# A change to a kernel

A Trainium2 kernel in raw Bass. Each change is traced through the code before it is run; then its result is given, and at the end why.

## The inputs

From the reference program:

~~~python
kernel_name = 'mk_prb_d1_jaxref_r8_15db8b'
_drawn_inputs = setup_inputs
def setup_inputs(seed: int=0):
    np.random.seed(seed)
    _w = jnp.asarray
    def _L0_attn_setup():
        import jax, jax.numpy as jnp
        import numpy as np
        B, S, D, H = (4, 256, 128, 16)
        DK = D // H
        def apply_rope(x, pos, inv_freq):
            sincos = pos[:, :, None].astype(jnp.float32) * inv_freq
            sin = jnp.repeat(jnp.sin(sincos), 2, axis=-1)[:, None]
            cos = jnp.repeat(jnp.cos(sincos), 2, axis=-1)[:, None]
            x_rot = jnp.stack([-x[..., 1::2], x[..., ::2]], axis=-1).reshape(x.shape)
            return x * cos + x_rot * sin
        key = jax.random.key(seed)
        ks = jax.random.split(key, 5)
        scale = 1.0 / np.sqrt(D)
        x = jax.random.normal(ks[0], (B, S, D), dtype=jnp.float32)
        W_q = jax.random.normal(ks[1], (D, D), dtype=jnp.float32) * scale
        W_k = jax.random.normal(ks[2], (D, D), dtype=jnp.float32) * scale
        W_v = jax.random.normal(ks[3], (D, D), dtype=jnp.float32) * scale
        W_o = jax.random.normal(ks[4], (D, D), dtype=jnp.float32) * scale
        return {'x': x, 'W_q': W_q, 'W_k': W_k, 'W_v': W_v, 'W_o': W_o}
    _L0_attn_in = _L0_attn_setup()
    def _L0_ffn_setup():
        import jax, jax.numpy as jnp
        import numpy as np
        E, K, D, F = (8, 2, 128, 512)
        EPS = 1e-06
        B, S = (2, 128)
        key = jax.random.key(seed)
        ks = jax.random.split(key, 6)
        s_in = 1.0 / np.sqrt(D)
        s_mid = 1.0 / np.sqrt(F)
        return {'x': jax.random.normal(ks[0], (B, S, D), dtype=jnp.float32), 'Wg': jax.random.normal(ks[1], (D, E), dtype=jnp.float32) * s_in, 'gamma': jnp.ones((E, D), dtype=jnp.float32), 'beta': jnp.zeros((E, D), dtype=jnp.float32), 'W1': jax.random.normal(ks[2], (E, D, F), dtype=jnp.float32) * s_in, 'b1': jnp.zeros((E, F), dtype=jnp.float32), 'W2': jax.random.normal(ks[3], (E, F, D), dtype=jnp.float32) * s_mid, 'b2': jnp.zeros((E, D), dtype=jnp.float32)}
    _L0_ffn_in = _L0_ffn_setup()
    _d = {'L0_attn_x': _L0_attn_in['x'], 'L0_attn_W_q': _L0_attn_in['W_q'], 'L0_attn_W_k': _L0_attn_in['W_k'], 'L0_attn_W_v': _L0_attn_in['W_v'], 'L0_attn_W_o': _L0_attn_in['W_o'], 'L0_ffn_Wg': _L0_ffn_in['Wg'], 'L0_ffn_gamma': _L0_ffn_in['gamma'], 'L0_ffn_beta': _L0_ffn_in['beta'], 'L0_ffn_W1': _L0_ffn_in['W1'], 'L0_ffn_b1': _L0_ffn_in['b1'], 'L0_ffn_W2': _L0_ffn_in['W2'], 'L0_ffn_b2': _L0_ffn_in['b2']}
    _x0 = _d['L0_attn_x']
    _d['L0_attn_x'] = jax.random.normal(jax.random.fold_in(jax.random.key(seed), 1), (4, 1024, 128), dtype=_x0.dtype)
    del _x0
    return _d
def setup_inputs(seed=0):
    import zlib
    import numpy as np
    out = dict(_drawn_inputs(seed))
    spreads = {'L0_ffn_gamma': (1.0, 0.2),
     'L0_ffn_beta': (0.0, 0.316),
     'L0_ffn_b1': (0.0, 0.319),
     'L0_ffn_b2': (0.0, 0.1)}
    factors = {}
    for name, (base, spread) in spreads.items():
        noise = np.random.default_rng([zlib.crc32(name.encode()), seed]).standard_normal(out[name].shape)
        drawn = base * np.exp(spread * noise) if base else spread * noise
        out[name] = jnp.asarray(drawn.astype(out[name].dtype))
    for name, factor in factors.items():
        out[name] = (out[name] * factor).astype(out[name].dtype)
    return out
~~~

## The kernel

This version passes the check below. Parts that the changes do not touch are left out, as marked.

~~~python
import math
from contextlib import ExitStack
import numpy as np
import concourse.bass as bass
from concourse import mybir
F32 = mybir.dt.float32
F32R = mybir.dt.float32r
BF16 = mybir.dt.bfloat16
I32 = mybir.dt.int32
U32 = mybir.dt.uint32
ALU = mybir.AluOpType
ACT = mybir.ActivationFunctionType
AX = mybir.AxisListType
P = 128
B, S, D = 4, 1024, 128
H, DK = 16, 8
E, F = 8, 512
T = B * S // P
TB = S // P
CH = 512
KB = S // P
FC = F // P
VW = DK + 1
QUADS = H // 4 * B
PER_QUAD = 2 * KB
PER_BATCH = 4 * PER_QUAD
STEPS = B * PER_BATCH
UNITS = 4
COPIES = 4
HIGH_BITS = -4096
ROPE_ORDER = ((0, 0), (0, 1), (1, 1), (1, 0))
SLOT_TILES = 72
TILE_BUFFERS = 4
SCATTER_LAG = TILE_BUFFERS + 2
NAME_FROM = 5
FIRST_ROW = 2 * TB * NAME_FROM
GROUP = 8
GROUPS = 2 * T // GROUP
W_LEN = F + F + FC + 2 + D
W2_AT, B1_AT, GA_AT, BE_AT, B2_AT = F, 2 * F, 2 * F + FC, 2 * F + FC + 1, 2 * F + FC + 2
LATE_E = 4
SCALE = 1.0 / math.sqrt(DK)
SAFE = 60.0
WO_AT, COLUMNS_AT = 3, 5
TURN_AT = {6: (1, 0), 7: (1, 1), 9: (2, 0), 11: (2, 1), 13: (3, 0), 15: (3, 1)}
VALUES_AT = {7 + k: (1 + k // 4, k % 4) for k in range(4 * (B - 1))}
TOP_AT = {4: 0, 11: 1, 15: 2, 19: 3}
XH_AT = 18
ROUTE_AT, RANKS_AT, PLACE_AT, SLOTS_AT = 20, 21, 23, 24
MARK_AT = {25 + 2 * g: g for g in range(GROUPS)}
INVERT_AT = {28 + 2 * g: g for g in range(GROUPS)}
TOKENS_AT = 43
PLAIN_AT = {PER_BATCH * b + 42 + 2 * r: (b + 1, r) for b in range(B - 1) for r in range(4)}
ROTATED_AT = {n + 1: piece for n, piece in PLAIN_AT.items()}
SQUARE_AT = {n + 3: piece for n, piece in PLAIN_AT.items()}
NORM_AT = {n + 5: piece for n, piece in PLAIN_AT.items()}
FLAG_AT = {PER_BATCH * b + 56: b + 1 for b in range(B - 1)}
BRANCH_AT = 60
PROJECT_AT = {PER_BATCH * (b + 1) + 3 + 2 * h: (b, h) for b in range(B - 1) for h in range(2)}
PROJECT_AT[STEPS - 4] = (B - 1, 0)
LOAD_AT, MERGE_FROM = 224, 232
MERGE_AT = {MERGE_FROM + 5 * b: b for b in range(B)}
FFN_FROM, DENSE_TILES = 50, 0
FREE_STEPS = [n for n in range(FFN_FROM, STEPS) if n not in PLAIN_AT and n not in ROTATED_AT
              and n not in PROJECT_AT]
FIRST, SECOND, WEIGHTS_AT = {}, {}, {}
used = 0
for t in range(SLOT_TILES):
    FIRST[FREE_STEPS[used]] = t
    used += t < SLOT_TILES - DENSE_TILES
    SECOND[FREE_STEPS[used]] = t - 1
    WEIGHTS_AT[FREE_STEPS[used]] = t + 2
    used += 1
SECOND[FREE_STEPS[used]] = SLOT_TILES - 1
SECOND = {n: t for n, t in SECOND.items() if t >= 0}
WEIGHTS_AT = {n: t for n, t in WEIGHTS_AT.items() if t < SLOT_TILES}
def bank_uses():
    count, use = [0, 0], {}
    def take(k, *piece):
        count[k] += 1
        use[piece] = count[k]
    take(0, "turn", 0, 0)
    take(1, "turn", 0, 1)
    take(0, "norm", 0)
    take(0, "bound", 0)
    for n in range(STEPS):
        if n == WO_AT:
            take(0, "wo")
        if n == COLUMNS_AT:
            take(1, "rows")
        if n in TURN_AT:
            take(0, "turn", *TURN_AT[n])
        if n in VALUES_AT:
            take(1, "values", *VALUES_AT[n])
        if n == RANKS_AT:
            take(1, "ranks")
        if n == min(INVERT_AT):
            take(1, "tokens")
        if n in PLAIN_AT:
            take(0, "plain", *PLAIN_AT[n])
        if n in ROTATED_AT:
            take(1, "rotated", *ROTATED_AT[n])
        if n in NORM_AT:
            take(0, "norm", *NORM_AT[n])
        if n in FLAG_AT:
            take(0, "bound", FLAG_AT[n])
        if n in PROJECT_AT:
            take(0, "out", *PROJECT_AT[n])
        if n == FFN_FROM - 1:
            take(1, "tile", 0)
        if n in FIRST:
            if FIRST[n] + 1 < SLOT_TILES:
                take(1, "tile", FIRST[n] + 1)
            take(0, "one", FIRST[n])
        if n in SECOND:
            take(1, "two", SECOND[n])
    take(0, "out", B - 1, 1)
    return use
USE = bank_uses()
def build(nc, x_d, wq_d, wk_d, wv_d, wo_d, wg_d, gamma_d, beta_d, w1_d, b1_d, w2_d, b2_d, cos_d, sin_d, const_d,
          out_d):
    ctx = ExitStack()
    with ctx:
        def sb(name, shape, dt=F32):
            return ctx.enter_context(nc.sbuf_tensor(name, shape, dt))
        def sem(name):
            return ctx.enter_context(nc.semaphore(name))
        xh_d = nc.dram_tensor("normed", [T * P, D], F32, kind="Internal").ap()
        y_d = nc.dram_tensor("token_out", [FIRST_ROW + 2 * T * P, D], F32, kind="Internal").ap()
# ... lines 130 to 138 left out
        xn_flat = xn[:, :, :].rearrange("p t d -> p (t d)")
# ... lines 140 to 156 left out
        turned = [sb(f"turned{k}", [P, CH]) for k in range(2)]
# ... lines 158 to 160 left out
        ident, before = const[:, 0:P], const[:, P:2 * P]
# ... lines 162 to 165 left out
        wr = sb("wr", [P, 4, D])
# ... lines 167 to 175 left out
        oT = sb("oT", [P, 2 * CH])
        stats = sb("stats", [P, T, 6])
        mv = sb("mv", [P, T, 2])
        small = sb("small", [P, 15, T])
# ... lines 180 to 190 left out
            "p (v c) -> p v c", v=2) for k in range(4))
        name_i = name_i.bitcast(I32)
        token = sb("token", [P, 2, SLOT_TILES], U32)
        owner_f = sb("owner_f", [1, 2, SLOT_TILES + 2])
        owner = sb("owner", [1, SLOT_TILES + 2], I32)
        head_of = sb("head_of", [P, 2 * H], BF16)
        square = oT[:, :].bitcast(BF16).rearrange("p (r c) -> p r c", r=4)
        norms = sb("norms", [P, 1])
        norm_b = sb("norm_b", [1, 3, H])
        flag_f = sb("flag_f", [1, B + 1])
        flag = sb("flag", [1, B], I32)
        shift = sb("shift", [P, S])
        mx = sb("mx", [P, 4 * TB])
        mrow = sb("mrow", [4 * TB, 3, P])
        sc = [ctx.enter_context(nc.psum_tensor(f"sc{k}", [P, 2 * CH], F32)) for k in range(2)]
        acc = [ctx.enter_context(nc.psum_tensor(f"acc{k}", [P, CH], F32)) for k in range(2)]
        bank = [ctx.enter_context(nc.psum_tensor(f"bank{k}", [P, CH], F32)) for k in range(2)]
# ... lines 208 to 218 left out
        bank_full = [sem(f"bank_full{k}") for k in range(2)]
        bank_taken = [sem(f"bank_taken{k}") for k in range(2)]
        sum_ok, sq_ok, flag_ok, table_in, head_ok = (
            sem(n) for n in ("sum_ok", "sq_ok", "flag_ok", "table_in", "head_ok"))
# ... lines 223 to 227 left out
        base_ok, w_ok, merged, out_ok = (sem(n) for n in ("base_ok", "w_ok", "merged", "out_ok"))
# ... lines 229 to 234 left out
        def wait(eng, s, value):
            if value > 0:
                eng.wait_ge(s, value)
        def body_steps(b):
            return range(PER_BATCH * b - 1, PER_BATCH * (b + 1) - 1)
# ... lines 240 to 248 left out
            def load_stack(q, cols, landed):
                g = q % 4
                for s in range(2):
                    for c in range(COPIES):
                        part = c // 2 if s == 0 else c % 2
                        sp.dma_start(stack[q % 2][s][c:P:COPIES, cols], hl[32 * g:32 * g + 32, s, part, cols]
                                     ).then_inc(landed, 16)
# ... lines 256 to 268 left out
            def load_outputs():
                sp.wait_ge(w_ok, SLOT_TILES)
                for k in range(TILE_BUFFERS):
                    sp.wait_ge(y_out[k], 16 * SLOT_TILES // TILE_BUFFERS)
                for b in range(B):
                    at = FIRST_ROW + 2 * S * b
                    sp.dma_start(y_in[b], y_d[at:at + 2 * S, :].rearrange("(p c) d -> p (c d)", p=P)
                                 ).then_inc(y_home[b], 16)
            def store_max(q):
                b = q // 4
                sp.wait_ge(m_split[b], q % 4 + 1)
                for j in range(4):
                    for i in range(2):
                        sp.dma_start(shift[32 * j + i:32 * j + i + 1, :].rearrange("o (q c) -> o q c", c=P),
                                     mrow[TB * j:TB * (j + 1), 1 + i, :]).then_inc(m_in[b], 16)
# ... lines 284 to 311 left out
        def _(pool):
            nc.gpsimd.memset(v9[:, :, :, :, DK:VW].rearrange("p b k h o -> p (b k h) o"), 1.0).then_inc(v_one, 1)
            for r in range(4):
                c, s = ROPE_ORDER[r]
                at = slice(c * CH, (c + 1) * CH)
                pool.wait_ge(high_ok, r + 1)
                nc.gpsimd.tensor_tensor(hl[:, s, 1, at], turned[r % 2][:, :], hl[:, s, 0, at], ALU.subtract
                                        ).then_inc(low_ok, 1)
            nc.gpsimd.memset(shift[:, :], 0.0).then_inc(shift_zero, 1)
            pool.wait_ge(wo_in, 16)
            nc.gpsimd.tensor_copy(wo_by_head[:, :].rearrange("o (j g d) -> o j g d", j=4, g=4),
                                  wr[:, 3, :].rearrange("o (g j d) -> o j g d", g=4, j=4)).then_inc(wo_sorted, 1)
            pool.wait_ge(ln_ok, 2)
            for t in range(TB, T):
                nc.gpsimd.tensor_scalar(xn[:, t, :], x[:, t, :], small[:, 6, t:t + 1], small[:, 8, t:t + 1],
                                        ALU.mult, ALU.add).then_inc(xn_pool, 1)
            pool.wait_ge(xh_scale, 1)
            for t in range(T):
                if t % 4 == 0:
                    b, h = t // TB, t // 4 % 2
                    pool.wait_ge(bank_taken[1 if t == 4 else 0], USE["turn", b, h])
                nc.gpsimd.tensor_scalar(xn[:, t, :], xn[:, t, :], small[:, 7, t:t + 1], None, ALU.mult
                                        ).then_inc(xh_ok, 1)
            pool.wait_ge(ws_ok, 1)
            for t in range(T):
                nc.gpsimd.tensor_scalar(x[:, t, :], x[:, t, :], small[:, 13, t:t + 1], small[:, 14, t:t + 1],
                                        ALU.mult, ALU.add).then_inc(base_ok, 1)
            pool.wait_ge(xh_out, 16 * B)
            pool.wait_ge(token_ok, 1)
            pool.wait_ge(owner_ok, 1)
            for t in range(SLOT_TILES + SCATTER_LAG):
                if t < SLOT_TILES:
                    if t >= TILE_BUFFERS:
                        pool.wait_ge(bank_taken[1], USE["tile", t - TILE_BUFFERS])
                    pool.indirect_dma_start(out=xt[t % TILE_BUFFERS], out_offset=None, in_=xh_d[:, :],
                                            in_offset=bass.IndirectOffsetOnAxis(ap=token[:, 0, t:t + 1], axis=0)
                                            ).then_inc(xt_in[t % TILE_BUFFERS], 16)
                if t >= SCATTER_LAG:
                    done = t - SCATTER_LAG
                    pool.wait_ge(bank_taken[1], USE["two", done])
                    pool.indirect_dma_start(out=y_d[:, :], in_=ys[done % TILE_BUFFERS], in_offset=None,
                                            out_offset=bass.IndirectOffsetOnAxis(ap=token[:, 1, done:done + 1], axis=0)
                                            ).then_inc(y_out[done % TILE_BUFFERS], 16)
        @block.tensor
        def _(pe):
            def enter_bank(k, *piece):
                wait(pe, bank_taken[k], USE[piece] - 1)
            pe.wait_ge(const_in, 16)
            pe.wait_ge(wqk_in, 32)
# ... lines 361 to 363 left out
            pe.wait_ge(wv_in, 16)
            nc.tensor.transpose(acc[1][:, 0:D], wr[:, 2, :], ident).then_inc(wv_tr, 1)
            def turn(b, h):
                if b == 0:
                    pe.wait_ge((xn_dve, xn_act)[h], 4)
                else:
                    pe.wait_ge(xn_pool, TB * (b - 1) + 4 * (h + 1))
                k = h if b == 0 else 0
                enter_bank(k, "turn", b, h)
                for u in range(4):
                    last = nc.tensor.transpose(bank[k][:, u * P:(u + 1) * P], xn[:, TB * b + 4 * h + u, :], ident)
                last.then_inc(bank_full[k], 1)
            def xnT_is_there(b, h):
                pe.wait_ge(bank_taken[1 if (b, h) == (0, 1) else 0], USE["turn", b, h])
            def values_of(dst, b, m):
                for u in range(2):
                    t = TB * b + 2 * m + u
                    last = nc.tensor.matmul(dst[:, u * (D + E):(u + 1) * (D + E)], xnT[:, t * P:(t + 1) * P],
                                            wvg[:, :], start=True, stop=True)
                return last
            def values(b, m):
                xnT_is_there(b, m // 2)
                enter_bank(1, "values", b, m)
                values_of(bank[1], b, m).then_inc(bank_full[1], 1)
            def project_qk(dst, b, c, k):
                return nc.tensor.matmul(dst, wT[:, k, :], xnT[:, b * S + c * CH:b * S + (c + 1) * CH], start=True,
                                        stop=True)
            def plain(b, r):
                c, s = ROPE_ORDER[r]
                enter_bank(0, "plain", b, r)
                project_qk(bank[0][:, :], b, c, 2 * s).then_inc(bank_full[0], 1)
            def rotated_too(b, r):
                c, s = ROPE_ORDER[r]
                enter_bank(1, "rotated", b, r)
                project_qk(bank[1][:, :], b, c, 2 * s + 1).then_inc(bank_full[1], 1)
            def head_norm(b, r):
                c, s = ROPE_ORDER[r]
                j = 32 * (2 * s + c)
                pe.wait_ge(sq_ok, 4 * b + r + 1)
                return nc.tensor.matmul(bank[0][j:j + 32, :], head_of[:, :], square[:, r, :], start=True, stop=True)
            def check_bound(b):
                enter_bank(0, "bound", b)
                nc.tensor.transpose(bank[0][0:1, 0:P], norms[:, :], ident).then_inc(bank_full[0], 1)
            turn(0, 0)
            turn(0, 1)
            pe.wait_ge(wT_ok, 6)
            for r in range(4):
                c, s = ROPE_ORDER[r]
                xnT_is_there(0, c)
                wait(pe, rope_out, r - 1)
                wait(pe, sq_ok, r - 1)
                for k in range(2):
                    last = project_qk(sc[r % 2][:, k * CH:(k + 1) * CH], 0, c, 2 * s + k)
                last.then_inc(proj, 1)
            pe.wait_ge(head_ok, 1)
            enter_bank(0, "norm", 0)
            for r in range(4):
                last = head_norm(0, r)
            last.then_inc(bank_full[0], 1)
            pe.wait_ge(wvg_ok, 1)
            pe.wait_ge(gate_in, 16)
            for m in range(2):
                values_of(acc[m % 2], 0, m).then_inc(v_mm, 1)
            check_bound(0)
            for m in range(2, 4):
# ... lines 429 to 444 left out
            def maxima(q):
# ... lines 446 to 450 left out
                for n in range(4 * TB):
                    j, t = n // TB, n % TB
                    wait(pe, m_red[b], 4 * TB * base + n - 1)
                    for half in range(2):
                        last = nc.tensor.matmul(sc[n % 2][:, half * CH:(half + 1) * CH],
# ... lines 456 to 462 left out
            def weigh(n):
                qh, kb = n // KB, n % KB
                b, g = qh // 8, qh // 2 % 4
                if kb == 0:
                    wait(pe, acc_out, qh - 1)
                pe.wait_ge(e_ok, 2 * n + 2)
                for j in range(4):
                    last = nc.tensor.matmul(acc[qh % 2][32 * j:32 * j + VW, :], v9[:, b, kb, 4 * g + j, :],
                                            ring[:, (2 * n + j // 2) % UNITS, j % 2, :],
                                            start=(kb == 0), stop=(kb == KB - 1))
                last.then_inc(pv_mm, 1)
            def turn_wo():
                pe.wait_ge(wo_sorted, 1)
                enter_bank(0, "wo")
                nc.tensor.transpose(bank[0][:, 0:D], wo_by_head[:, :], ident).then_inc(bank_full[0], 1)
            def turn_rows():
                pe.wait_ge(rows_in, 48)
                enter_bank(1, "rows")
                nc.tensor.transpose(bank[1][:, 0:48], rows[0:48, :], ident[0:48, 0:48]).then_inc(bank_full[1], 1)
            def ranks():
                pe.wait_ge(pick_ok, 1)
                enter_bank(1, "ranks")
                nc.tensor.matmul(bank[1][:, 0:T * E], before, cnt[:, 0, :, :], start=True, stop=True)
                nc.tensor.matmul(bank[1][:, T * E:2 * T * E], ones[:, :], cnt[:, 0, :, :], start=True, stop=True
                                 ).then_inc(bank_full[1], 1)
            def invert(g):
                pe.wait_ge(mark_ok, g + 1)
                if g == 0:
                    enter_bank(1, "tokens")
                for i in range(GROUP):
                    last = nc.tensor.matmul(bank[1][:, 0:2 * SLOT_TILES], place_mark[g % 2][:, i, :],
                                            named[g % 2][:, i, :, :].rearrange("p v c -> p (v c)"),
                                            start=(g == 0 and i == 0), stop=(g == GROUPS - 1 and i == GROUP - 1))
                last.then_inc(mark_mm if g < GROUPS - 1 else bank_full[1], 1)
            def tile_in(t):
                pe.wait_ge(xt_in[t % TILE_BUFFERS], 16 * (t // TILE_BUFFERS + 1))
                enter_bank(1, "tile", t)
                nc.tensor.transpose(bank[1][:, 0:P], xt[t % TILE_BUFFERS], ident).then_inc(bank_full[1], 1)
            def layer_one(t):
                pe.wait_ge(w_ok, t + 1)
                pe.wait_ge(bank_taken[1], USE["tile", t])
                enter_bank(0, "one", t)
                for c in range(FC):
                    last = nc.tensor.matmul(bank[0][:, c * P:(c + 1) * P], w_tile[t % 3][:, c * P:(c + 1) * P],
                                            xsT[t % 2], start=True, stop=True)
                last.then_inc(bank_full[0], 1)
            def layer_two(t):
                pe.wait_ge(bank_taken[0], USE["one", t])
                enter_bank(1, "two", t)
                for c in range(FC):
                    last = nc.tensor.matmul(bank[1][:, 0:D], hT[t % 2][:, c, :],
                                            w_tile[t % 3][:, W2_AT + c * D:W2_AT + (c + 1) * D],
                                            start=(c == 0), stop=(c == FC - 1))
                last.then_inc(bank_full[1], 1)
            def project_out(b, h):
                pe.wait_ge(oT_ok, 2 * b + h + 1)
                enter_bank(0, "out", b, h)
                for i in range(4):
                    last = nc.tensor.matmul(bank[0][:, i * D:(i + 1) * D],
                                            oT[:, h * CH + i * P:h * CH + (i + 1) * P], woT[:, :], start=True,
                                            stop=True)
                last.then_inc(bank_full[0], 1)
            def aside(n):
                if n == WO_AT:
# ... lines 527 to 535 left out
                if n in INVERT_AT:
                    invert(INVERT_AT[n])
                if n in PLAIN_AT:
                    plain(*PLAIN_AT[n])
                if n in ROTATED_AT:
                    rotated_too(*ROTATED_AT[n])
                if n in NORM_AT:
                    enter_bank(0, "norm", *NORM_AT[n])
                    head_norm(*NORM_AT[n]).then_inc(bank_full[0], 1)
                if n in FLAG_AT:
                    check_bound(FLAG_AT[n])
                if n in PROJECT_AT:
                    project_out(*PROJECT_AT[n])
                if n == FFN_FROM - 1:
                    tile_in(0)
                if n in FIRST:
                    if FIRST[n] + 1 < SLOT_TILES:
                        tile_in(FIRST[n] + 1)
                    layer_one(FIRST[n])
                if n in SECOND:
                    layer_two(SECOND[n])
            def attend(b, slow):
                following = None
                for n in body_steps(b):
                    q = (n + 1) // PER_QUAD
                    if n + 1 == 0:
                        pe.wait_ge(first_in, 16 * 2 * COPIES)
                        if slow:
                            pe.wait_ge(stack_in[0], 16 * 2 * COPIES)
                    elif n + 1 == 4:
                        pe.wait_ge(stack_in[0], 16 * 2 * COPIES)
                    elif (n + 1) % PER_QUAD == 0:
                        pe.wait_ge(stack_in[q % 2], 16 * 2 * COPIES * (q // 2 + 1))
                    if slow and (n + 1) % PER_QUAD == 0:
                        maxima(q)
                    for u in range(2):
                        wait(pe, e_ok, 2 * n + u + 1)
                        scores(n + 1, u, slow)
                    if n == 0:
                        pe.wait_ge(v_act, 8)
                        pe.wait_ge(v_one, 1)
                        pe.wait_ge(acc_clear, 2)
                    if n >= 0:
                        if n % PER_BATCH == 0 and n > 0:
                            pe.wait_ge(v_ok, 4 * (n // PER_BATCH))
                        weigh(n)
                        aside(n)
                    if not slow and n == PER_BATCH * b + BRANCH_AT and b + 1 < B:
                        following = flag_of(b + 1)
                return following
            def flag_of(b):
                pe.wait_ge(flag_ok, b + 1)
                return pe.value_load(flag[0:1, b:b + 1], min_val=0, max_val=1)
            def batches(b, fast):
                with pe.If(fast == 1):
                    following = attend(b, False)
                    if b + 1 < B:
                        batches(b + 1, following)
                with pe.Else():
                    for later in range(b, B):
                        attend(later, True)
# ... lines 597 to 600 left out
        def _(act):
            act.dma_start(const[:, :], const_d).then_inc(const_in, 16)
            for k, w in enumerate((wq_d, wk_d)):
                act.dma_start(wr[:, k, :], w).then_inc(wqk_in, 16)
            act.dma_start(cos[:, :], cos_d).then_inc(rope_in, 16)
            act.dma_start(sin[:, :], sin_d).then_inc(rope_in, 16)
            act.wait_ge(const_in, 16)
            nc.scalar.activation(small[:, 1, 0:1], ident[:, 0:1], ACT.Exp).then_inc(table_in, 1)
            act.wait_ge(wqk_tr, 1)
            ps = acc[0][:, 0:2 * D].rearrange("p (k d) -> p k d", k=2)
# ... lines 611 to 619 left out
            for t in range(4, TB):
                nc.scalar.activation(xn[:, t, :], x[:, t, :], ACT.Identity, scale=small[:, 6, t:t + 1],
                                     bias=small[:, 8, t:t + 1]).then_inc(xn_act, 1)
            act.wait_ge(bank_full[1], USE["turn", 0, 1])
            nc.scalar.copy(xnT[:, CH:2 * CH], bank[1][:, :]).then_inc(bank_taken[1], 1)
            for r in range(4):
                act.wait_ge(proj, r + 1)
                nc.scalar.activation(square[:, r, :], sc[r % 2][:, 0:CH], ACT.Square).then_inc(sq_ok, 1)
            for m in range(4):
                act.wait_ge(v_mm, m + 1)
                src = acc[m % 2][:, 0:2 * (D + E)].rearrange("p (t c) -> p t c", t=2)
                nc.scalar.copy(v9[:, 0, 2 * m:2 * m + 2, :, 0:DK],
                               src[:, :, 0:D].rearrange("p t (h d) -> p t h d", h=H)).then_inc(v_act, 1)
                nc.scalar.copy(score[:, 2 * m:2 * m + 2, :], src[:, :, D:D + E]).then_inc(v_act, 1)
            act.wait_ge(table_in, 1)
            for n in range(STEPS):
                for u in range(2):
                    act.wait_ge(s_mm, 2 * n + u + 1)
                    nc.scalar.activation(ring[:, (2 * n + u) % UNITS, :, :],
                                         sc[u][:, :].rearrange("p (h c) -> p h c", h=2),
                                         ACT.Exp, scale=SCALE).then_inc(e_ok, 1)
                if n in SQUARE_AT:
                    b, r = SQUARE_AT[n]
                    act.wait_ge(sum_ok, 4 * (b - 1) + r + 1)
                    nc.scalar.activation(square[:, r, :], turned[r % 2][:, :], ACT.Square).then_inc(sq_ok, 1)
                if n == RANKS_AT:
                    act.wait_ge(gap_ok, 1)
                    nc.scalar.activation(small[:, 1, :], small[:, 0, :], ACT.Exp).then_inc(gate_exp, 1)
        @block.vector
        def _(v):
            chain = [0]
            def link(ins):
                chain[0] += 1
                ins.then_inc(dve, 1)
                v.wait_ge(dve, chain[0])
            def bank_is_full(k, *piece):
                v.wait_ge(bank_full[k], USE[piece])
            nc.vector.memset(ones[:, :], 1.0).then_inc(ones_ok, 1)
            v.wait_ge(const_in, 16)
            nc.vector.tensor_copy(head_of[:, :], head_row).then_inc(head_ok, 1)
            def rsqrt(src, dst, ts, done=None):
                val, tmp, half = small[:, src, ts], small[:, 10, ts], small[:, 12, ts]
# ... lines 662 to 674 left out
            def moments(b):
                v.wait_ge(x_in[b], 16)
                for t in range(TB * b, TB * (b + 1)):
                    last = nc.vector.bn_stats(stats[:, t, :], x[:, t, :])
                link(last)
                for t in range(TB * b, TB * (b + 1)):
                    last = nc.vector.bn_aggr(mv[:, t, :], stats[:, t, :])
                link(last)
            def factors(ts):
                link(nc.vector.tensor_scalar(small[:, 9, ts], mv[:, ts, 1], 1e-5, None, ALU.add))
                rsqrt(9, 6, ts)
                nc.vector.scalar_tensor_tensor(out=small[:, 8, ts], in0=mv[:, ts, 0], scalar=-1.0,
                                               in1=small[:, 6, ts], op0=ALU.mult, op1=ALU.mult).then_inc(ln_ok, 1)
            def split_high(r):
                c, s = ROPE_ORDER[r]
                at = slice(c * CH, (c + 1) * CH)
                return nc.vector.tensor_scalar(hl[:, s, 0, at].bitcast(I32), turned[r % 2][:, :].bitcast(I32),
                                               HIGH_BITS, None, ALU.bitwise_and)
            def bound(b):
                bank_is_full(0, "norm", b)
                nc.vector.reduce_max(norms[:, :], bank[0][:, :], AX.X).then_inc(bank_taken[0], 1)
            def part_bound(b, r):
                c, s = ROPE_ORDER[r]
                j = 32 * (2 * s + c)
                bank_is_full(0, "norm", b, r)
                nc.vector.reduce_max(norms[j:j + 32, :], bank[0][j:j + 32, :], AX.X).then_inc(bank_taken[0], 1)
            def decide(b):
                bank_is_full(0, "bound", b)
                of_rows = bank[0][0:1, 0:P].rearrange("o (s c h) -> o s c h", s=2, c=2)
                for k in range(2):
                    last = nc.vector.reduce_max(norm_b[:, k, :], of_rows[:, k, :, 0:H].rearrange("o c h -> o h c"), AX.X)
                last.then_inc(bank_taken[0], 1)
                v.wait_ge(bank_taken[0], USE["bound", b])
                link(nc.vector.tensor_tensor(norm_b[:, 2, :], norm_b[:, 0, :], norm_b[:, 1, :], ALU.mult))
                link(nc.vector.reduce_max(flag_f[:, B:B + 1], norm_b[:, 2, :], AX.X))
                if b == 0:
                    link(nc.vector.tensor_scalar(flag_f[:, 0:1], flag_f[:, B:B + 1], (SAFE / SCALE) ** 2, None,
                                                 ALU.is_le))
                else:
                    link(nc.vector.scalar_tensor_tensor(out=flag_f[:, b:b + 1], in0=flag_f[:, B:B + 1],
                                                        scalar=(SAFE / SCALE) ** 2, in1=flag_f[:, b - 1:b],
                                                        op0=ALU.is_le, op1=ALU.mult))
                nc.vector.tensor_copy(flag[:, b:b + 1], flag_f[:, b:b + 1]).then_inc(flag_ok, 1)
# ... lines 718 to 720 left out
            for t in range(4):
                nc.vector.tensor_scalar(xn[:, t, :], x[:, t, :], small[:, 6, t:t + 1], small[:, 8, t:t + 1],
                                        ALU.mult, ALU.add).then_inc(xn_dve, 1)
            bank_is_full(0, "turn", 0, 0)
            nc.vector.tensor_copy(xnT[:, 0:CH], bank[0][:, :]).then_inc(bank_taken[0], 1)
            v.wait_ge(rope_in, 32)
            for r in range(4):
# ... lines 728 to 731 left out
                nc.vector.tensor_tensor(rotated[:, :], sc[r % 2][:, CH:2 * CH], sin[:, at], ALU.mult)
                v.wait_ge(sq_ok, r + 1)
                nc.vector.tensor_tensor(turned[r % 2][:, :], sc[r % 2][:, 0:CH], cos[:, at], ALU.mult
                                        ).then_inc(rope_out, 1)
# ... lines 736 to 780 left out
            def take_wo():
                bank_is_full(0, "wo")
                nc.vector.tensor_copy(woT[:, :], bank[0][:, 0:D]).then_inc(bank_taken[0], 1)
            def take_rows():
                bank_is_full(1, "rows")
                nc.vector.tensor_copy(w_all[:, :, B1_AT:B1_AT + FC],
                                      bank[1][:, 0:32].rearrange("p (e c) -> p e c", e=E))
                nc.vector.tensor_copy(w_all[:, :, GA_AT], bank[1][:, 32:40])
                nc.vector.tensor_copy(w_all[:, :, BE_AT], bank[1][:, 40:48]).then_inc(bank_taken[1], 1)
            def take_turned(b, h):
                bank_is_full(0, "turn", b, h)
                at = b * S + h * CH
                nc.vector.tensor_copy(xnT[:, at:at + CH], bank[0][:, :]).then_inc(bank_taken[0], 1)
            def take_values(b, m):
                t = TB * b + 2 * m
                bank_is_full(1, "values", b, m)
                src = bank[1][:, 0:2 * (D + E)].rearrange("p (t c) -> p t c", t=2)
                nc.vector.tensor_copy(v9[:, b, 2 * m:2 * m + 2, :, 0:DK],
                                      src[:, :, 0:D].rearrange("p t (h d) -> p t h d", h=H)).then_inc(v_ok, 1)
                nc.vector.tensor_copy(score[:, t:t + 2, :], src[:, :, D:D + E]).then_inc(bank_taken[1], 1)
            def tops(b):
                if b > 0:
                    v.wait_ge(bank_taken[1], USE["values", b, 3])
                for t in range(TB * b, TB * (b + 1)):
                    last = nc.vector.max(top[:, t, :], score[:, t, :])
                link(last)
                for t in range(TB * b, TB * (b + 1)):
                    last = nc.vector.max_index(topi[:, t, :], top[:, t, :], score[:, t, :])
                link(last)
            def route():
                nc.vector.tensor_tensor(small[:, 0, :], top[:, :, 1], top[:, :, 0], ALU.subtract).then_inc(gap_ok, 1)
                link(nc.vector.tensor_copy(topf[:, :, :], topi[:, :, 0:2]))
                for k in range(2):
                    link(nc.vector.tensor_tensor(pick[:, k, :, :], iota_e.unsqueeze(1).to_broadcast([P, T, E]),
                                                 topf[:, :, k:k + 1].to_broadcast([P, T, E]), ALU.is_equal))
                nc.vector.tensor_tensor(cnt[:, 0, :, :], pick[:, 0, :, :], pick[:, 1, :, :], ALU.add
                                        ).then_inc(pick_ok, 1)
            def take_ranks():
                bank_is_full(1, "ranks")
                nc.vector.tensor_copy(rank[:, :, :, :], bank[1][:, :].rearrange("p (a t e) -> p a t e", a=2, e=E)
                                      ).then_inc(bank_taken[1], 1)
            def gates():
                v.wait_ge(gate_exp, 1)
                e, w1, w2, ws = small[:, 1, :], small[:, 2, :], small[:, 3, :], small[:, 4, :]
                link(nc.vector.tensor_scalar(w2, e, 1.0, None, ALU.add))
                link(nc.vector.reciprocal(w1, w2))
                link(nc.vector.tensor_tensor(w2, e, w1, ALU.mult))
                link(nc.vector.tensor_tensor(ws, w1, w2, ALU.add))
                link(nc.vector.tensor_tensor(small[:, 11, :], ws, small[:, 6, :], ALU.mult))
                nc.vector.tensor_tensor(small[:, 14, :], ws, small[:, 8, :], ALU.mult)
                nc.vector.tensor_scalar(small[:, 13, :], small[:, 11, :], 1.0, None, ALU.add).then_inc(ws_ok, 1)
# ... lines 832 to 873 left out
            def halves_of_slots():
                v.wait_ge(slot_ok, 2)
                both = slot[:, :, :].rearrange("p k t -> p (k t)").bitcast(I32)
                nc.vector.tensor_scalar(slot_i[:, 0, :], both, 7, None, ALU.arith_shift_right)
                link(nc.vector.tensor_scalar(slot_i[:, 1, :], both, P - 1, None, ALU.bitwise_and))
                link(nc.vector.tensor_copy(slot_hl[:, :, :], slot_i[:, :, :]))
# ... lines 880 to 894 left out
            def tokens():
# ... lines 896 to 913 left out
                nc.vector.scalar_tensor_tensor(out=token[:, 1, :], in0=row, scalar=float(2 * TB), in1=half_f[:, 1, :],
                                               op0=ALU.mult, op1=ALU.add).then_inc(token_ok, 1)
            def take_plain(b, r):
                c = ROPE_ORDER[r][0]
                at = slice(c * CH, (c + 1) * CH)
                bank_is_full(0, "plain", b, r)
                nc.vector.tensor_tensor(turned[r % 2][:, :], bank[0][:, :], cos[:, at], ALU.mult
                                        ).then_inc(bank_taken[0], 1)
            def take_rotated(b, r):
                c = ROPE_ORDER[r][0]
                at = slice(c * CH, (c + 1) * CH)
                bank_is_full(1, "rotated", b, r)
                nc.vector.tensor_tensor(rotated[:, :], bank[1][:, :], sin[:, at], ALU.mult
                                        ).then_inc(bank_taken[1], 1)
            def split(b, r):
                c, s = ROPE_ORDER[r]
                at = slice(c * CH, (c + 1) * CH)
                v.wait_ge(bank_taken[0], USE["plain", b, r])
                v.wait_ge(bank_taken[1], USE["rotated", b, r])
                nc.vector.tensor_tensor(turned[r % 2][:, :], turned[r % 2][:, :], rotated[:, :], ALU.add
                                        ).then_inc(sum_ok, 1)
                v.wait_ge(sum_ok, 4 * (b - 1) + r + 1)
                for k in range(2):
                    v.wait_ge(stack_in[k], 16 * 2 * COPIES * 2 * b)
                link(split_high(r))
                nc.vector.tensor_tensor(hl[:, s, 1, at], turned[r % 2][:, :], hl[:, s, 0, at], ALU.subtract
                                        ).then_inc(low_ok, 1)
            def add_out(b, h):
                t = TB * b + 4 * h
                bank_is_full(0, "out", b, h)
                nc.vector.tensor_tensor(x[:, t:t + 4, :], bank[0][:, :].rearrange("p (t d) -> p t d", t=4),
                                        x[:, t:t + 4, :], ALU.add).then_inc(bank_taken[0], 1)
            def weights(t):
                e = v.value_load(owner[0:1, t:t + 1], min_val=0, max_val=E - 1)
                if t >= 3:
                    v.wait_ge(bank_taken[1], USE["two", t - 3])
                nc.vector.tensor_copy(w_tile[t % 3], w_all[:, bass.ds(e, 1), :].rearrange("p o w -> p (o w)")
                                      ).then_inc(w_ok, 1)
            def columns(t):
                bank_is_full(1, "tile", t)
                v.wait_ge(w_ok, t + 1)
                nc.vector.tensor_scalar(xsT[t % 2], bank[1][:, 0:P], w_tile[t % 3][:, GA_AT:GA_AT + 1],
                                        w_tile[t % 3][:, BE_AT:BE_AT + 1], ALU.mult, ALU.add
                                        ).then_inc(bank_taken[1], 1)
            def relu(t):
                bank_is_full(0, "one", t)
                for c in range(FC):
                    last = nc.vector.tensor_scalar(hT[t % 2][:, c, :], bank[0][:, c * P:(c + 1) * P],
                                                   w_tile[t % 3][:, B1_AT + c:B1_AT + c + 1], 0.0, ALU.add, ALU.max)
                last.then_inc(bank_taken[0], 1)
            def rows_out(t):
                bank_is_full(1, "two", t)
                wait(v, y_out[t % TILE_BUFFERS], 16 * (t // TILE_BUFFERS))
                nc.vector.tensor_tensor(ys[t % TILE_BUFFERS], bank[1][:, 0:D], w_tile[t % 3][:, B2_AT:B2_AT + D], ALU.add
                                        ).then_inc(bank_taken[1], 1)
            def merge(b):
                v.wait_ge(y_home[b], 16)
                y = y_in[b].rearrange("p (t k d) -> p t k d", t=TB, k=2)
                for k in range(2):
                    for u in range(TB):
                        t = TB * b + u
                        last = nc.vector.scalar_tensor_tensor(out=x[:, t, :], in0=y[:, u, k, :],
                                                              scalar=small[:, 2 + k, t:t + 1], in1=x[:, t, :],
                                                              op0=ALU.mult, op1=ALU.add)
                    if k == 0:
                        link(last)
                last.then_inc(merged, 1)
            def aside(n):
# ... lines 982 to 1005 left out
                    tokens()
                if n in PLAIN_AT:
                    take_plain(*PLAIN_AT[n])
                if n in ROTATED_AT:
                    take_rotated(*ROTATED_AT[n])
                    split(*ROTATED_AT[n])
                if n in NORM_AT:
                    part_bound(*NORM_AT[n])
                if n in FLAG_AT:
                    decide(FLAG_AT[n])
                if n in PROJECT_AT:
                    add_out(*PROJECT_AT[n])
                if n == FFN_FROM - 1:
                    v.wait_ge(base_ok, T)
                    v.wait_ge(exp_in, 16 * 3 * E)
                    v.wait_ge(owner_ok, 1)
                    weights(0)
                    columns(0)
                    weights(1)
                if n in FIRST:
                    if FIRST[n] + 1 < SLOT_TILES:
                        columns(FIRST[n] + 1)
                    relu(FIRST[n])
                if n in SECOND:
                    rows_out(SECOND[n])
                if n in WEIGHTS_AT:
                    weights(WEIGHTS_AT[n])
                if n in MERGE_AT:
                    merge(MERGE_AT[n])
            for b in range(B):
                v.wait_ge(flag_ok, b + 1)
                fast = v.value_load(flag[0:1, b:b + 1], min_val=0, max_val=1)
                for n in body_steps(b):
                    if (n + 1) % PER_QUAD == 0:
# ... lines 1040 to 1045 left out
def positions():
    return np.arange(S).reshape(P, TB).T.reshape(S)
def rope_tables():
    inv_freq = (np.float32(1.0) / np.power(np.float32(10000.0), np.arange(0, DK, 2, dtype=np.float32)
                                           / np.float32(DK))).astype(np.float32)
    angle = positions().astype(np.float32)[None, :] * np.tile(np.repeat(inv_freq, 2), H)[:, None]
    return np.cos(angle).astype(np.float32), np.sin(angle).astype(np.float32)
# ... lines 1053 to 1064 left out
INPUTS = ["L0_attn_x", "L0_attn_W_q", "L0_attn_W_k", "L0_attn_W_v", "L0_attn_W_o", "L0_ffn_Wg", "L0_ffn_gamma",
          "L0_ffn_beta", "L0_ffn_W1", "L0_ffn_b1", "L0_ffn_W2", "L0_ffn_b2"]
def kernel(**inputs):
# ... lines 1068 to 1074 left out
    for name, a in given:
        arrays[name] = a
        args.append(nc.dram_tensor(name, a.shape, mybir.dt.from_np(a.dtype), kind="ExternalInput").ap())
    args.append(nc.dram_tensor("out", (B, S, D), F32, kind="ExternalOutput").ap())
# ... lines 1079 to 1081 left out
~~~

## The check

Each version is built for the chip and then run in the instruction-level simulator with its race detector on. The run must end, and the outputs must be finite and agree with the reference within bounds. A version can fail by a data race, a semaphore race, a deadlock, NaN or inf, wrong values, a read of memory that it has not written, or a refusal by the build. The simulator fills memory that was never written with NaN and refuses most reads of bytes that still belong to an earlier tile.

## Change 1, to the kernel above

~~~diff
--- before.py
+++ after.py
@@ -47,20 +47,16 @@
 TOP_AT = {4: 0, 11: 1, 15: 2, 19: 3}
 XH_AT = 18
 ROUTE_AT, RANKS_AT, PLACE_AT, SLOTS_AT = 20, 21, 23, 24
-MARK_AT = {25 + 2 * g: g for g in range(GROUPS)}
-INVERT_AT = {28 + 2 * g: g for g in range(GROUPS)}
-TOKENS_AT = 43
-PLAIN_AT = {PER_BATCH * b + 42 + 2 * r: (b + 1, r) for b in range(B - 1) for r in range(4)}
+MARK_AT = {27 + 2 * g: g for g in range(GROUPS)}
+INVERT_AT = {30 + 2 * g: g for g in range(GROUPS)}
+TOKENS_AT = 46
+PLAIN_AT = {46 + 2 * r: (1, r) for r in range(4)}
+PLAIN_AT.update({PER_BATCH * b + 37 + 4 * r: (b + 1, r) for b in range(1, B - 1) for r in range(4)})
 ROTATED_AT = {n + 1: piece for n, piece in PLAIN_AT.items()}
 SQUARE_AT = {n + 3: piece for n, piece in PLAIN_AT.items()}
-NORM_AT = {n + 5: piece for n, piece in PLAIN_AT.items()}
-FLAG_AT = {PER_BATCH * b + 56: b + 1 for b in range(B - 1)}
-BRANCH_AT = 60
 PROJECT_AT = {PER_BATCH * (b + 1) + 3 + 2 * h: (b, h) for b in range(B - 1) for h in range(2)}
 PROJECT_AT[STEPS - 4] = (B - 1, 0)
-LOAD_AT, MERGE_FROM = 224, 232
-MERGE_AT = {MERGE_FROM + 5 * b: b for b in range(B)}
-FFN_FROM, DENSE_TILES = 50, 0
+FFN_FROM, DENSE_TILES = 54, 0
 FREE_STEPS = [n for n in range(FFN_FROM, STEPS) if n not in PLAIN_AT and n not in ROTATED_AT
               and n not in PROJECT_AT]
 FIRST, SECOND, WEIGHTS_AT = {}, {}, {}
@@ -74,6 +70,13 @@
 SECOND[FREE_STEPS[used]] = SLOT_TILES - 1
 SECOND = {n: t for n, t in SECOND.items() if t >= 0}
 WEIGHTS_AT = {n: t for n, t in WEIGHTS_AT.items() if t < SLOT_TILES}
+LEAVES_BANK = [n for n in SECOND if n not in FIRST and n % KB]
+NORM_AT = {min(n for n in LEAVES_BANK if n >= max(m for m in SQUARE_AT if SQUARE_AT[m][0] == b) + 1): b
+           for b in range(1, B)}
+FLAG_AT = {min(m for m in LEAVES_BANK if m >= n + 2): b for n, b in NORM_AT.items()}
+BRANCH_AT = 61
+LOAD_AT = max(SECOND) + 2
+MERGE_AT = {LOAD_AT + 8 + 5 * b: b for b in range(B)}
 def bank_uses():
     count, use = [0, 0], {}
     def take(k, *piece):
@@ -101,7 +104,7 @@
         if n in ROTATED_AT:
             take(1, "rotated", *ROTATED_AT[n])
         if n in NORM_AT:
-            take(0, "norm", *NORM_AT[n])
+            take(0, "norm", NORM_AT[n])
         if n in FLAG_AT:
             take(0, "bound", FLAG_AT[n])
         if n in PROJECT_AT:
@@ -194,7 +197,11 @@
         owner_f = sb("owner_f", [1, 2, SLOT_TILES + 2])
         owner = sb("owner", [1, SLOT_TILES + 2], I32)
         head_of = sb("head_of", [P, 2 * H], BF16)
-        square = oT[:, :].bitcast(BF16).rearrange("p (r c) -> p r c", r=4)
+        square_homes = (wr[:, :, :].rearrange("p k d -> p (k d)"), xn_flat[:, 3 * W_LEN:3 * W_LEN + CH])
+        first_squares = oT[:, :].bitcast(BF16).rearrange("p (r c) -> p r c", r=4)
+        later_squares = [home.bitcast(BF16).rearrange("p (r c) -> p r c", r=2)[:, r, :] for home in square_homes
+                         for r in range(2)]
+        square = [[first_squares[:, r, :] for r in range(4)]] + [later_squares] * (B - 1)
         norms = sb("norms", [P, 1])
         norm_b = sb("norm_b", [1, 3, H])
         flag_f = sb("flag_f", [1, B + 1])
@@ -333,9 +340,6 @@
                 nc.gpsimd.tensor_scalar(xn[:, t, :], xn[:, t, :], small[:, 7, t:t + 1], None, ALU.mult
                                         ).then_inc(xh_ok, 1)
             pool.wait_ge(ws_ok, 1)
-            for t in range(T):
-                nc.gpsimd.tensor_scalar(x[:, t, :], x[:, t, :], small[:, 13, t:t + 1], small[:, 14, t:t + 1],
-                                        ALU.mult, ALU.add).then_inc(base_ok, 1)
             pool.wait_ge(xh_out, 16 * B)
             pool.wait_ge(token_ok, 1)
             pool.wait_ge(owner_ok, 1)
@@ -346,6 +350,10 @@
                     pool.indirect_dma_start(out=xt[t % TILE_BUFFERS], out_offset=None, in_=xh_d[:, :],
                                             in_offset=bass.IndirectOffsetOnAxis(ap=token[:, 0, t:t + 1], axis=0)
                                             ).then_inc(xt_in[t % TILE_BUFFERS], 16)
+                if TILE_BUFFERS <= t < TILE_BUFFERS + T // 4:
+                    for base in range(4 * (t - TILE_BUFFERS), 4 * (t - TILE_BUFFERS) + 4):
+                        nc.gpsimd.tensor_scalar(x[:, base, :], x[:, base, :], small[:, 13, base:base + 1],
+                                                small[:, 14, base:base + 1], ALU.mult, ALU.add).then_inc(base_ok, 1)
                 if t >= SCATTER_LAG:
                     done = t - SCATTER_LAG
                     pool.wait_ge(bank_taken[1], USE["two", done])
@@ -396,11 +404,14 @@
                 c, s = ROPE_ORDER[r]
                 enter_bank(1, "rotated", b, r)
                 project_qk(bank[1][:, :], b, c, 2 * s + 1).then_inc(bank_full[1], 1)
-            def head_norm(b, r):
-                c, s = ROPE_ORDER[r]
-                j = 32 * (2 * s + c)
-                pe.wait_ge(sq_ok, 4 * b + r + 1)
-                return nc.tensor.matmul(bank[0][j:j + 32, :], head_of[:, :], square[:, r, :], start=True, stop=True)
+            def head_norms(b):
+                enter_bank(0, "norm", b)
+                pe.wait_ge(sq_ok, 4 * b + 4)
+                for r in range(4):
+                    c, s = ROPE_ORDER[r]
+                    j = 32 * (2 * s + c)
+                    last = nc.tensor.matmul(bank[0][j:j + 32, :], head_of[:, :], square[b][r], start=True, stop=True)
+                last.then_inc(bank_full[0], 1)
             def check_bound(b):
                 enter_bank(0, "bound", b)
                 nc.tensor.transpose(bank[0][0:1, 0:P], norms[:, :], ident).then_inc(bank_full[0], 1)
@@ -416,10 +427,7 @@
                     last = project_qk(sc[r % 2][:, k * CH:(k + 1) * CH], 0, c, 2 * s + k)
                 last.then_inc(proj, 1)
             pe.wait_ge(head_ok, 1)
-            enter_bank(0, "norm", 0)
-            for r in range(4):
-                last = head_norm(0, r)
-            last.then_inc(bank_full[0], 1)
+            head_norms(0)
             pe.wait_ge(wvg_ok, 1)
             pe.wait_ge(gate_in, 16)
             for m in range(2):
@@ -539,11 +547,6 @@
                     plain(*PLAIN_AT[n])
                 if n in ROTATED_AT:
                     rotated_too(*ROTATED_AT[n])
-                if n in NORM_AT:
-                    enter_bank(0, "norm", *NORM_AT[n])
-                    head_norm(*NORM_AT[n]).then_inc(bank_full[0], 1)
-                if n in FLAG_AT:
-                    check_bound(FLAG_AT[n])
                 if n in PROJECT_AT:
                     project_out(*PROJECT_AT[n])
                 if n == FFN_FROM - 1:
@@ -554,6 +557,10 @@
                     layer_one(FIRST[n])
                 if n in SECOND:
                     layer_two(SECOND[n])
+                if n in NORM_AT:
+                    head_norms(NORM_AT[n])
+                if n in FLAG_AT:
+                    check_bound(FLAG_AT[n])
             def attend(b, slow):
                 following = None
                 for n in body_steps(b):
@@ -624,7 +631,7 @@
             nc.scalar.copy(xnT[:, CH:2 * CH], bank[1][:, :]).then_inc(bank_taken[1], 1)
             for r in range(4):
                 act.wait_ge(proj, r + 1)
-                nc.scalar.activation(square[:, r, :], sc[r % 2][:, 0:CH], ACT.Square).then_inc(sq_ok, 1)
+                nc.scalar.activation(square[0][r], sc[r % 2][:, 0:CH], ACT.Square).then_inc(sq_ok, 1)
             for m in range(4):
                 act.wait_ge(v_mm, m + 1)
                 src = acc[m % 2][:, 0:2 * (D + E)].rearrange("p (t c) -> p t c", t=2)
@@ -641,7 +648,7 @@
                 if n in SQUARE_AT:
                     b, r = SQUARE_AT[n]
                     act.wait_ge(sum_ok, 4 * (b - 1) + r + 1)
-                    nc.scalar.activation(square[:, r, :], turned[r % 2][:, :], ACT.Square).then_inc(sq_ok, 1)
+                    nc.scalar.activation(square[b][r], turned[r % 2][:, :], ACT.Square).then_inc(sq_ok, 1)
                 if n == RANKS_AT:
                     act.wait_ge(gap_ok, 1)
                     nc.scalar.activation(small[:, 1, :], small[:, 0, :], ACT.Exp).then_inc(gate_exp, 1)
@@ -693,11 +700,6 @@
             def bound(b):
                 bank_is_full(0, "norm", b)
                 nc.vector.reduce_max(norms[:, :], bank[0][:, :], AX.X).then_inc(bank_taken[0], 1)
-            def part_bound(b, r):
-                c, s = ROPE_ORDER[r]
-                j = 32 * (2 * s + c)
-                bank_is_full(0, "norm", b, r)
-                nc.vector.reduce_max(norms[j:j + 32, :], bank[0][j:j + 32, :], AX.X).then_inc(bank_taken[0], 1)
             def decide(b):
                 bank_is_full(0, "bound", b)
                 of_rows = bank[0][0:1, 0:P].rearrange("o (s c h) -> o s c h", s=2, c=2)
@@ -941,6 +943,7 @@
             def add_out(b, h):
                 t = TB * b + 4 * h
                 bank_is_full(0, "out", b, h)
+                v.wait_ge(base_ok, t + 4)
                 nc.vector.tensor_tensor(x[:, t:t + 4, :], bank[0][:, :].rearrange("p (t d) -> p t d", t=4),
                                         x[:, t:t + 4, :], ALU.add).then_inc(bank_taken[0], 1)
             def weights(t):
@@ -1009,14 +1012,9 @@
                 if n in ROTATED_AT:
                     take_rotated(*ROTATED_AT[n])
                     split(*ROTATED_AT[n])
-                if n in NORM_AT:
-                    part_bound(*NORM_AT[n])
-                if n in FLAG_AT:
-                    decide(FLAG_AT[n])
                 if n in PROJECT_AT:
                     add_out(*PROJECT_AT[n])
                 if n == FFN_FROM - 1:
-                    v.wait_ge(base_ok, T)
                     v.wait_ge(exp_in, 16 * 3 * E)
                     v.wait_ge(owner_ok, 1)
                     weights(0)
@@ -1030,6 +1028,10 @@
                     rows_out(SECOND[n])
                 if n in WEIGHTS_AT:
                     weights(WEIGHTS_AT[n])
+                if n in NORM_AT:
+                    bound(NORM_AT[n])
+                if n in FLAG_AT:
+                    decide(FLAG_AT[n])
                 if n in MERGE_AT:
                     merge(MERGE_AT[n])
             for b in range(B):
~~~

### Trace

1. The hunks, in order.
 - Schedule constants: MARK, INVERT, TOKENS, PLAIN, FFN_FROM move. NORM, FLAG, BRANCH, LOAD and MERGE are derived later.
 - `bank_uses`: one "norm" use of bank 0 per later batch instead of four.
 - `square`: batch 0 stays in `oT`; later batches go to `wr` and `xn_flat[:, 3 * W_LEN:3 * W_LEN + CH]`.
 - Pool: the base loop on `x` moves into the tile loop, four rows per trip.
 - PE: `head_norms(b)`, placed with `check_bound` after `layer_two`.
 - ACT: the destination of Square.
 - Vector: `part_bound` goes, `bound` is reused, `add_out` waits `base_ok`, and the wait `base_ok, T` before the FFN is removed.

2. Numbers. KB=8, PER_BATCH=64, STEPS=256, T=32, GROUPS=8. MARK is 27..41, INVERT 30..44, TOKENS 46. PLAIN is 46,48,50,52; 101,105,109,113; 165,169,173,177. ROTATED is one later, SQUARE three later, PROJECT 67,69,131,133,195,197,252. FREE_STEPS starts at 54. FIRST takes even indices and SECOND odd ones; FREE[144] has 22 skipped steps before it, so max(SECOND)=220. LOAD_AT=222 and MERGE_AT is 230,235,240,245, all below 256.

3. NORM and FLAG. The last square for b=1 is 55, so n >= 56; step 55 holds tile -1 and is filtered, so NORM is 57 and FLAG 59. For b=2: 117 has index 117-54-10=53, odd, so NORM 117 and FLAG 119. For b=3: 181 has index 107, so NORM 181 and FLAG 183. None is divisible by 8. Branches at 61, 125 and 189 come after the flags, so `flag_of` waits for something already enqueued.

4. Do bank counts match the issue order? Norm and bound steps are SECOND-only, so bank 0 has no other use in them; placing them after `layer_two` does not alter bank 0's order. At step 53 the count takes "rotated" and then "tile 0"; PE runs `rotated_too` then `tile_in(0)`, and Vector runs `take_rotated`, `split`, `columns(0)`. Bank 1 is held by "tokens" from 30 until Vector's step 46; the next use is ROTATED at 47. The counts agree.

5. `head_norms(b)`: four matmuls at j=0,32,64,96, each 32 columns into its own quadrant with `start=True`. The Trainium skill (PSUM) limits what `first_mm` clears to the bank and the quadrants written, so they do not disturb each other. `bound` reads all 128 partitions after `USE["norm", b]`. `check_bound` reads `norms` after `enter_bank(0, "bound", b)`, which counts that take.

6. Can ACT or PE lock at the squares? ACT at 55 needs `sum_ok` 4, from Vector's split at 53. PE at 57 needs `sq_ok` 8; `weigh(57)` already waits `e_ok` 116, by which point ACT has passed step 55. The split at 102 waits for quads 6 and 7 in the stacks; quad 7's buffer is freed by quad 5, steps 80 to 95. No cycle shows in the printed lines.

7. `turned[r % 2]`: square r=0 is at 49, `take_plain` r=2 at 50. PE's plain at 50 follows `e_ok` 102, after ACT's step 49, and Vector waits for that matmul. The reuse is ordered.

8. New square homes. `wr` is 4*128=512 fp32, or 1024 bf16, two squares. Its last visible reader is Pool's copy of `wr[:, 3, :]`, covered by `wo_sorted`, `turn_wo`, `take_wo`, then `sum_ok`. The xn part: W_LEN=1158, 3474+512=3986 <= 4096, so it fits. It lies over xn tiles 27 to 31. Is ACT's write at 53 after the `xh_out` stores read them? The SP lines and Vector's aside lines are left out, as are lines 140 to 156 that may place other views there. This cannot be decided from the print. Reuse by b=2 at 104 is ordered: its `sum_ok` follows `bound(1)` at 57, which waits on PE's reads.

9. Base rows. Trip t=4 does rows 0..3, t=5 rows 4..7, t=11 rows 28..31. `add_out(0,0)` at 67 waits `base_ok` 4; Pool's t=4 needs only tile 0's take, from Vector's step 53. `add_out(2,1)` at 197 waits 24, from t=9. None of these waits can block Pool's progress, since the takes that Pool waits for ahead of those base rows come earlier in Vector's order. No deadlock.

10. Who else touches `x` after the base work? `merge(b)` reads and writes `x[:, t, :]`: `in1=x[:, t, :]` with `out=x[:, t, :]`. Its only own wait is `v.wait_ge(y_home[b], 16)`. Formerly the wait `base_ok, T` at step 49 covered all rows. Now the covering waits are those of `add_out` issued earlier in Vector's order:
 - merge(0) at 230, rows 0..7: `add_out(0,1)` waited 8.
 - merge(1) at 235, rows 8..15: `add_out(1,1)` waited 16.
 - merge(2) at 240, rows 16..23: `add_out(2,1)` waited 24.
 - merge(3) at 245, rows 24..31: `add_out(3,0)` is at STEPS-4=252 and waits 28; `add_out(3,1)` comes after the steps and waits 32. Both are later than 245.
 So at 245 the largest printed wait on `base_ok` is 24, and rows 24..31 have none.

11. Does another chain order merge(3)? Pool's base rows 24..31 are at t=10 and 11. Later Pool scatters raise `y_out`; SP's `load_outputs` waits on them and raises `y_home`; merge waits on that. The chain rests on Pool's compute having completed when a later Pool DMA is issued or lands. Between them Pool waits only on `bank_taken[1]`, never on `base_ok`. The Trainium skill (GPSIMD) says consecutive Pool instructions are not a barrier between the Q7 cores: a core starts the next instruction when its own share is done. The DMA page says a pair of Q7 cores generates the descriptors. So these pages do not show that a scatter's completion stands for the other cores' writes of `x`. In practice some sixty tiles lie between, so the values would very probably be right; what is missing is an ordering edge.

12. Is the passing code's reliance on a last increment a counterexample? `link(last)` and `take_rows` put the increment on the last compute instruction of an engine, whose in-order completion carries earlier ones. A DMA's increment is posted by the DMA engines, so it does not have that property. Lines 982 to 1005 of Vector's aside are left out; a wait on `base_ok` there would close this, but none is printed.

13. Weighing. Bank counts, square reads, flags and waits hold. The riskiest places are merge(3) against Pool's base rows 24..31, which lost its full `base_ok` wait, and, less decidable, the xn home of squares. Values should be right and nothing hangs; the forecast is that the race detector reports Pool's write of `x` against Vector's access in merge(3). Remaining doubt: whether the detector counts Pool's program order into a DMA's completion.

Verdict before the run: it fails with a data race (chance of passing: 42 in 100).

### Result

The version failed with a data race.

~~~text
RaceCondition: Single-core race (core 0)
READ(x) without proper synchronization with prior op WRITE(x) which is Pool instruction #108, but this READ is only synchronized with Pool instructions through #105.
Prior Instruction I-702 :  PL TensorScalarPtr out=[dt.float32@x_set+3072:[[4096, 128], [1, 128]]] in=[dt.float32@x_set+3072:[[4096, 128], [1, 128]], dt.float32@small_set+440:[[480, 128], [1, 1]], dt.float32@small_set+472:[[480, 128], [1, 1]]] op0=AluOpType.mult reverse0=False op1=AluOpType.add reverse1=False apply_transpose=False is_tensor_scalar_addr=False is_scalar_tensor_tensor=False is_tensor_tensor_scan=False negate_second_output=False  update:S[base_ok]++1
Current Instruction I-28311 : DVE TensorScalarPtr wait:S[y_home3]>=16 out=[dt.float32@x_set+3072:[[4096, 128], [1, 128]]] in=[dt.float32@w_all_set+2048:[[9264, 128], [1, 128]], dt.float32@small_set+88:[[480, 128], [1, 1]], dt.float32@x_set+3072:[[4096, 128], [1, 128]]] op0=AluOpType.mult reverse0=False op1=AluOpType.add reverse1=False apply_transpose=False is_tensor_scalar_addr=False is_scalar_tensor_tensor=True is_tensor_tensor_scan=False negate_second_output=False 
~~~

## Trying a fix

Steps 10 and 11 found it. `x_set+3072` is row 24, and `y_home3` marks `merge(3)`. Pool #105 fits row 23, counted by the `base_ok` wait for 24. #108 fits row 24, past one scatter and one gather.

~~~diff
--- before.py
+++ after.py
@@ -972,4 +972,5 @@
             def merge(b):
                 v.wait_ge(y_home[b], 16)
+                v.wait_ge(base_ok, TB * (b + 1))
                 y = y_in[b].rearrange("p (t k d) -> p t k d", t=TB, k=2)
                 for k in range(2):
~~~

`merge(3)` now waits for 32 on `base_ok`, which counts row 31, so all of rows 24 to 31 are ordered before its accesses. The other merges wait for 8, 16 and 24, already reached. Pool raises the counter at its trips 4 to 11 without needing a merge, so no deadlock follows. What remains is a later fault in the left-out output stores or in the values, which seems unlikely. Chance of passing: 90 in 100.

The patched version passed the check.

The run confirms that the added wait in `merge` removes the report and that the output agrees within the bounds; the patched version was not run on a chip. It cures the fault, because each base instruction raises `base_ok` itself. For the first three batches the wait adds no order, since `add_out` has already waited as far. Moving Pool's base work into the tile loop is kept, and nothing is given up.

## Why change 1 failed

In `add_out` and `merge`, Vector's accesses to a row of `x` must be ordered after Pool's update of that row, here by a wait that counts it; a scatter's completion is not credited to Pool's earlier computes that Pool had neither waited for nor drained, as those of rows 24 to 31 here. Before the change, `v.wait_ge(base_ok, T)` protected these lines.

The GPSIMD page says Pool order is no barrier between Q7 cores; it does not say whether a later Pool DMA's completion covers Pool's earlier computes on a chip. Stale data is unlikely at that distance; neither version was run on a chip.

The trace in hindsight. The forecast of a data race was right. Step 10 decided it: "at 245 the largest printed wait on `base_ok` is 24". Step 11 rightly rejected the chain through scatters and `y_home`. Step 13's doubt, "whether the detector counts Pool's program order into a DMA's completion", is settled: it does not. Step 8's doubt about the xn home of the squares rested on left-out lines; the patched version keeps that home and passes the simulator, which leaves the chip open. Step 12's caveat on the left-out part of `aside` is settled as well: the message shows that no such wait covered row 24. Two slips changed nothing in the forecast: step 1 counts BRANCH among the derived constants, but `BRANCH_AT = 61` is a plain number, and step 10's "Its only own wait" leaves out the wait on `dve` inside `link(last)`, which counts only Vector's own instructions.

To carry over. When one full wait is replaced by partial waits at some consumers, list every other access to the buffer, reads and writes, and check that some wait ordered before each covers its rows; a later DMA's completion did not stand for Pool's earlier compute here.
